# A change to a kernel

A Trainium2 kernel in raw Bass. Each change is traced through the code before it is run; then its result is given, and at the end why.

## The inputs

The reference program's inputs, by name, type and shape:

~~~text
L0_attn_a_x: float32 [16, 512, 256]
L0_attn_a_Wq: float32 [256, 256]
L0_attn_a_bq: float32 [256]
L0_attn_a_Wk: float32 [256, 256]
L0_attn_a_bk: float32 [256]
L0_attn_a_Wv: float32 [256, 256]
L0_attn_a_bv: float32 [256]
L0_attn_a_Wo: float32 [256, 256]
L0_attn_a_bo: float32 [256]
L0_attn_b_Wqkv: float32 [256, 768]
L0_attn_b_Wout: float32 [256, 256]
L0_attn_b_bout: float32 [256]
L0_ffn_w_gate: int32 [768, 256]
L0_ffn_w_up: int32 [768, 256]
L0_ffn_w_down: int32 [256, 768]
~~~

## The kernel

This version passes the check below. Parts that the changes do not touch are left out, as marked.

~~~python
import numpy as np
import concourse.bass as bass
from concourse import mybir
from concourse.alu_op_type import AluOpType as ALU
from contextlib import ExitStack
F32, F32R = mybir.dt.float32, mybir.dt.float32r
F16, BF16, I32 = mybir.dt.float16, mybir.dt.bfloat16, mybir.dt.int32
ACT = mybir.ActivationFunctionType
AX = mybir.AxisListType
SEQS, S, D = 16, 512, 256
HEADS, DH = 16, 16
HID = 768
P = 128
NT, KT, FT = S // P, D // P, HID // P
GROUPS = 4
HALF, GLOBALS = 32, 4
MASKED = -1e30
EPS = 1e-5
SM_SCALE = float(DH) ** -0.5
DEQUANT = float(np.float32(1.0 / 127.0))
EXACT = 2048.0
HB = S // 2 // NT
ROWS, MAX_ROWS = 3 * DH, 2
MAX_SCALE = 2.0 ** 15
Q_PARTS, K_PARTS = (0, 1, 0), (0, 0, 1)
def head(j, c):
    return HEADS // 2 * (c // 2) + 2 * j + c % 2
def window(t, half):
    first = t * P + half * HB - HALF
    a, b = max(first, 0), min(first + P, S)
# ... lines 31 to 35 left out
PAIRS_A, PAIRS_D, PAIRS_N = 1 + 2 * GROUPS, HEADS * NT // 2, GROUPS * NU_B // 2
UNITS = {"A": 2 * PAIRS_A, "D": 2 * PAIRS_D, "N": 2 * PAIRS_N}
USES = {"A": GROUPS, "B": 3 * GROUPS}
RING = 8
LAG = {"A": 0, "B": 2, "VB": 2, "RB": 2, "PA": 0, "VA": 0, "OB": 3, "OA": 1, "F2": 3, "F1": 1, "PB": 1, "NA": -1}
ORDER = ("VB", "RB", "PA", "VA", "OB", "OA", "F2", "F1", "PB", "NA")
LNS, FS, OS, PS = ("F2", "F1", "PB", "NA"), ("F2", "F1"), ("OB", "OA"), ("PA", "PB")
GU = {"VB": 2, "RB": 4, "PA": 6, "VA": 2, "OB": 2, "OA": 2, "F2": 2 + 2 * FT, "F1": 2 + 2 * FT, "PB": 6}
DU = {"F2": 2, "F1": 2}
FIRST, STEADY = 3, 12
AT = {
    "A1": (31.31, 2.63), "MM": 54.89, "TM": 57.28, "MX": 54.98, "GM": 65.44, "A2": (65.67, 65.85, 6.32),
    "AV": (75.37, 91.17, 105.67, 118.37), "AT": (77.26, 94.86, 104.91, 117.68), "AO": (81.66, 90.99, 99.16, 115.64),
    "AD": 121.18, "AR": 123.12, "AW": 124,
    "D": (11.64, 40.59, 54.33, 98.75), "DS": (1.84, 1.75, 2, 1.92), "N": (29.63, 52.93, 77.82, 114.22), "NS": (1.89, 2.31, 2.08, 1.07),
    "CM": (1.98, 2.37, 3.64, 1.4),
    "BV": (35.73, 39.16, 42.98, 60.87, 62.44, 67.27, 85.89, 92.1, 92.71, 122.5, 123.78, 0),
    "BT": (46.48, 67.47, 98.07, 4.16), "BO": (54.46, 71.14, 87.11, 6.72), "DT": 114.67, "BR": 109.74, "BW": 119.4,
    "UL": (1.22, 8.37, 38.52, 58.75), "RL": (16.91, 28.84, 53.59, 69.46),
    "VB": (0, 1.02), "VBC": (0.86, 0.95), "VA": (20.95, 21.08), "VAC": (19.92, 23.5), "GW": 31.06, "GL": 36.84,
    "W": (2.46, 4.59, 4.68, 4.7), "W1": (1.94, 4.22, 4.7, 8.3), "W2": (0, 1.12, 10.38, 15.73),
    "PA": (13.66, 14.37, 17.08, 19.2), "PA1": (13.33, 14.73, 16.32, 18.4), "PA2": (13.25, 14.13, 19.17, 19.19),
    "PB": (122.21, 122.78, 123.24, 123.24), "PB1": (118.2, 118.99, 121.32, 123.69), "PB2": (118.57, 121.21, 121.32, 123.31),
    "SL": (17.63, 25.57, 30.38, 34.32),
    "XL": 11.2, "BI": 17.28, "OR": (3.03, 13.42), "OL": (8.48, 16.33),
    "OB": (14.75, 15.17, 15.94, 16.46, 18.29, 18.44, 21.09, 23.11, 28.27, 29.14),
    "OA": (28.72, 28.97, 30.85, 31.88, 32.01, 32.16, 34.54, 34.7, 35.12, 36.13),
    "F2N": (29.95, 31.33, 33.04, 33.25, 34.28, 35.83), "F1N": (40.51, 42.59, 47.17, 48.82, 53.31, 57),
    "PBN": (107.02, 107.55, 109.59, 110.84, 110.91, 110.96), "NAN": (112.2, 117.76, 119.45, 122.13, 122.51, 123.41),
    "PAX": (9.67, 11.03), "F2X": (38.97, 38.22), "F1X": (70.33, 71.69), "PBX": (116.66, 111.32),
    "F2": (39.57, 45.36, 50.44, 56.21, 59.23, 62.66), "F1": (72.2, 76.3, 82.15, 90.52, 94.89, 98.89),
    "FU": (2.1, 1.93), "FH": (2.32, 1.44), "FI": (3.71, 4.2), "FJ": (5, 4.35), "FD": (8.23, 8.84),
    "F2E": (58.97, 73.17), "F1E": (94.25, 105.68),
    "XS": 72.51, "XA": 79.93, "XO": 100.23, "XB": 123.32,
}
def places():
    at = []
    def put(place, kind, n=0, block=None):
        at.append((place, kind, n, block))
    def puts(name, kind, block):
        for n, place in enumerate(AT[name]):
            put(place, kind, n, block)
# ... lines 78 to 80 left out
    for kind in ("MM", "TM", "MX", "GM", "AD", "AR", "AW"):
        put(AT[kind], kind, 0, "A")
    for kind in ("AV", "AT", "AO"):
        puts(kind, kind, "A")
# ... lines 85 to 90 left out
    for kind in ("BV", "BT", "BO"):
        for n, place in enumerate(AT[kind]):
            put(place, kind, n, "OB" if n == len(AT[kind]) - 1 else "B")
    for kind in ("DT", "BR", "BW"):
        put(AT[kind], kind, 0, "B")
    puts("UL", "UL", "B"), puts("RL", "RL", "B")
    for block in ("VB", "VA"):
        puts(block, "V", block), puts(block + "C", "VC", block)
    put(AT["GW"], "GW", 0, "VA"), put(AT["GL"], "GL", 0, "VA")
    for kind in ("W", "W1", "W2"):
        puts(kind, kind, "RB")
    for block in PS:
        for kind in ("", "1", "2"):
            puts(block + kind, "T" + kind, block)
    puts("SL", "SL", "PA")
    put(AT["XL"], "XL", 0, "OA"), put(AT["BI"], "BI", 0, "OA")
    for n, block in enumerate(OS):
        put(AT["OR"][n], "OR", 0, block), put(AT["OL"][n], "OL", 0, block)
        for i, kind in enumerate(("OM", "OH", "OW", "O", "OX")):
            for u in range(2):
                put(AT[block][2 * i + u], kind, u, block)
    for block in LNS:
        for i, place in enumerate(AT[block + "N"]):
            put(place, f"N{i}", 0, block)
    for block in ("PA", "F2", "F1", "PB"):
        put(AT[block + "X"][0], "X", 0, block), put(AT[block + "X"][1], "X1", 0, block)
    for n, block in enumerate(FS):
        for i, place in enumerate(AT[block]):
            for kind in "GUHIJD":
                put(place + (AT["F" + kind][n] if kind != "G" else 0), kind, i, block)
        puts(block + "E", "E", block)
    put(AT["XS"], "XS", 0, "F2"), put(AT["XA"], "XA", 0, "NA"), put(AT["XO"], "XO", 0, "PB"), put(AT["XB"], "XB", 0, "B")
    return sorted(at, key=lambda place: place[0])
# ... lines 124 to 126 left out
class Count:
# ... lines 128 to 133 left out
    def at(self, turn):
        return self.const + self.per * turn if isinstance(turn, int) or not self.per else turn * self.per + self.const
    @property
    def some(self):
        return self.const > 0
class Slot:
    def __init__(self, k, per):
        self.k, self.per = k, per
        self.seq = {b: Count(k - lag, per) for b, lag in LAG.items()}
# ... lines 143 to 146 left out
    def before(self, block, at=None):
# ... lines 148 to 151 left out
    def gu(self, block):
        return self.total(GU, block)
# ... lines 154 to 161 left out
    def ln(self, block):
        return self.last().ln("NA") if block == "PA" else self.nth(LNS, block)
# ... lines 164 to 166 left out
    def staged(self, kind, j, back=0):
# ... lines 168 to 174 left out
    at = s.items.index((kind, n)) - 2
# ... lines 176 to 179 left out
def spread(ap, n):
    return bass.AP(tensor=ap.tensor, offset=ap.offset, ap=[list(x) for x in ap.ap] + [[0, n]])
def build(nc, x_in, Wq, bq, Wk, bk, Wv, bv, Wo, bo, Wqkv, Wout, bout, w_gate, w_up, w_down,
# ... lines 183 to 187 left out
    v_scr = nc.dram_tensor("v_scr", (HEADS * GLOBALS, HEADS, DH + 1), F32).ap()
    o_scr = {b: nc.dram_tensor(f"o_scr_{b}", (GROUPS, P, S), F32).ap() for b in "AB"}
    r_scr = {b: nc.dram_tensor(f"r_scr_{b}", (GROUPS * 4, S), F32).ap() for b in "AB"}
    x_scr = nc.dram_tensor("x_scr", (SEQS, P, NT, D), F32).ap()
    ctx = ExitStack()
    with ctx:
# ... lines 194 to 206 left out
        cos = sb("cos", [P, S], F32)
        sin = sb("sin", [P, S], F32)
        band = [sb(f"band{i}", [P, S], BF16) for i in range(2)]
# ... lines 210 to 231 left out
        xT = [[sb(f"xT{b}{i}", [P, KT, S], F32R) for i in range(2)] for b in range(2)]
        XT_OF = {"F2": xT[0], "F1": xT[1], "PA": xT[0], "PB": xT[1], "VA": xT[0], "VB": xT[1]}
# ... lines 234 to 239 left out
        src_a = sb("src_a", [P, 2, 2, KT, S], F16)
        src_b = sb("src_b", [P, 2, 2, 2, KT, S], F16)
        pack_a = sb("pack_a", [P, GROUPS, 2, KT, S], F16)
        pack_b = sb("pack_b", [P, 2, 2, 2, KT, S], F16)
        v_aug = {b: sb(f"v_aug_{b}", [P, NT, HEADS, DH + 1], F32) for b in "AB"}
        v_glob = sb("v_glob", [P, HEADS, DH + 1], F32)
# ... lines 246 to 250 left out
        ntopT = sb("ntopT", [2 * HEADS, S], F16)
        ntop_glob = sb("ntop_glob", [2 * HEADS, HEADS, GLOBALS], F16)
        probs_gk = sb("probs_gk", [P, S], F32)
        probs_gq = sb("probs_gq", [P, NT, HEADS, GLOBALS], F32)
        probs = {b: sb(f"probs_{b}", [P, RING, S], F32) for b in "AB"}
# ... lines 256 to 258 left out
        o_raw = [sb(f"o_raw{i}", [P, S], F32) for i in range(2)]
        on = xn[:, :, :].rearrange("p t n -> p (t n)").rearrange("p (u s) -> p u s", u=KT)
        rden_on = sb("rden_on", [P, KT, S], F32)
        tmp = sb("tmp", [P, 4, S], F32)
        h = [sb(f"h{i}", [P, 2, S], F32R) for i in range(2)]
        s_bank = [ctx.enter_context(nc.psum_tensor(f"s_bank{i}", [P, S], F32)) for i in range(4)]
        o_bank = ctx.enter_context(nc.psum_tensor("o_bank", [P, S], F32))
        gu_bank = [ctx.enter_context(nc.psum_tensor(f"gu_bank{i}", [P, S], F32)) for i in range(2)]
        d_bank = ctx.enter_context(nc.psum_tensor("d_bank", [P, S], F32))
# ... lines 268 to 280 left out
        a_packed = [sem(f"a_packed{j}") for j in range(GROUPS)]
        u_packed = [sem(f"u_packed{j}") for j in range(GROUPS)]
        r_packed = [sem(f"r_packed{j}") for j in range(GROUPS)]
# ... lines 284 to 295 left out
        a_scores = sem("a_scores")
# ... lines 297 to 325 left out
        gu_taken = sem("gu_taken")
# ... lines 327 to 344 left out
        def stage(tile, at, *shape):
            a = tile[:, at:at + int(np.prod(shape))]
            names = "abc"[:len(shape)]
            return a.rearrange(f"p ({' '.join(names)}) -> p {' '.join(names)}", **dict(zip(names, shape)))
        st_b = pack_b[:, :, :, :, :, :].rearrange("p a b c d s -> p (a b c d s)").bitcast(F32)
        st_a = pack_a[:, :, :, :, :].rearrange("p a b c s -> p (a b c s)").bitcast(F32)
# ... lines 351 to 358 left out
        st2 = src_b[:, :, :, :, :, :].rearrange("p a b c d s -> p (a b c d s)").bitcast(F32)
        st_gT = st2[:, 0:KT * HID].rearrange("p (k n) -> p k n", k=KT)
        st_uT = st2[:, KT * HID:2 * KT * HID].rearrange("p (k n) -> p k n", k=KT)
        all_banks = [b[:, :] for b in s_bank] + [o_bank[:, :]] + [b[:, :] for b in gu_bank] + [d_bank[:, :]]
        NW, NC, NSPLIT, NBANKS = 12, 15, 4, 15
        def tokens(bank):
            return bank[:, :].rearrange("p (t n) -> p t n", n=D)
        def score_bank(s, kind, n, e=0):
# ... lines 367 to 372 stand in the diff
            for st_w, w in zip(st_qkv + [st_o], (Wq, Wk, Wv, Wo)):
                sp.dma_start(st_w, w.rearrange("(t p) n -> p t n", p=P)).then_inc(w_in, 16)
            sp.dma_start(st_bqkv, Wqkv.rearrange("(t p) n -> p t n", p=P)).then_inc(w_in, 16)
            for n, w in enumerate((w_gate, w_up, w_down)):
                rows = w.shape[0] // P
                dst = st_f32[n].bitcast(I32).rearrange("p (t n) -> p t n", t=rows)
                sp.dma_start(dst, w.rearrange("(t p) n -> p t n", p=P)).then_inc(w_in, 16)
            for jj in range(2):
                for c2 in range(2):
                    rows = Wout.rearrange("(c u j r) n -> c j r u n", c=2, u=2, j=2)[c2, jj]
                    first = 4 * DH * jj + 2 * DH * c2
                    sp.dma_start(st_brows[first:first + 2 * DH], rows).then_inc(w_in, 16)
            for dst, a in ((cos, cos_in), (sin, sin_in), (eye, eye_in), (swap, swap_in), (strip, strip_in)):
                sp.dma_start(dst[:, :], a).then_inc(c_in, 16)
# ... lines 387 to 392 left out
            for n, b in enumerate((bq, bk)):
                sp.dma_start(qk_bias[:, 2 * n:2 * n + 2], b.rearrange("(t p) -> p t", p=P),
                             allow_slow_non_contiguous=True).then_inc(c_in, 16)
            for dst, b in ((v_bias, bv), (o_bias[0], bo), (o_bias[1], bout)):
                sp.dma_start(dst[:, :], b.partition_broadcast(P)).then_inc(c_in, 16)
            sp.dma_start(v_scr.rearrange("a h d -> a (h d)"), v_fill_in).then_inc(fills_in, 16)
            for n, (dst, a) in enumerate(((w_g, st_gT), (w_u, st_uT), (w_d, st_dT))):
                sp.wait_ge(w_staged, (4, 8, 11)[n])
                sp.dma_start(dst[:, :, :].bitcast(F32), a).then_inc(w_raw, 16)
            sp.wait_ge(w_flag, 3)
            for e in range(2):
# ... lines 404 to 425 stand in the diff
                if j == 0 and rotated:
                    sp.wait_ge(rot_ready, ((seq + 1) * 4).at(turn))
                elif j == 0:
                    sp.wait_ge(gu_taken, (s.last().gu("PB") + 6).at(turn))
                if j >= 2:
                    sp.wait_ge(scores, (seq * units + units // GROUPS * (j - 1)).at(turn))
                elif seq.some:
# ... lines 433 to 439 stand in the diff
                    for n in range(MAX_ROWS):
                        row = HB * e + ROWS + n
                        for tile in range(KT):
                            first = HEADS * n + HEADS // 2 * tile
                            sp.dma_start(pack_a[row:row + 1, :, 0, tile, :], ntopT[first + e:first + HEADS // 2:2, :]).then_inc(ntop_in, 16)
            def store_global_values(s, turn):
                seq = s.seq["VA"]
                sp.wait_ge(gu_taken, (s.gu("VA") + 1).at(turn))
                if seq.some:
                    sp.wait_ge(v_glob_in, (seq * 16).at(turn))
                step = (DH + 1) * HEADS
                blocks_of = bass.AP(tensor=v_scr.tensor, offset=v_scr.offset,
                                    ap=[[step, GLOBALS], [GLOBALS * step + DH + 1, HEADS], [1, DH + 1]])
                sp.dma_start(blocks_of, v_aug["A"][0:GLOBALS, 0, :, :]).then_inc(v_glob_out, 16)
            def load_global_values(s, turn):
                seq = s.seq["VA"]
                sp.wait_ge(v_glob_out, ((seq + 1) * 16).at(turn))
                if seq.some:
                    sp.wait_ge(a_used, (seq * USES["A"]).at(turn))
                width = HEADS * (DH + 1)
                twice = bass.AP(tensor=v_scr.tensor, offset=v_scr.offset, ap=[[0, 2], [width, HEADS * GLOBALS], [1, width]])
# ... lines 461 to 472 left out
            def load_reciprocals(s, o, turn):
                kind = o[1]
                sp.wait_ge(rden_out[kind], ((s.seq[o] + 1) * 16).at(turn))
                if s.nth(OS, o).some:
                    sp.wait_ge(on_scaled, (s.nth(OS, o) * KT).at(turn))
                for u in range(KT):
                    rows = r_scr[kind][8 * u:8 * u + 8]
                    sp.dma_start(rden_on[:, u, :], bass.AP(tensor=rows.tensor, offset=rows.offset, ap=[[S, 8], [0, DH], [1, S]]))\
# ... lines 481 to 485 left out
            def load_outputs(s, o, turn):
                kind = o[1]
                if s.nth(OS, o).some:
# ... lines 489 to 492 left out
                for u in range(KT):
                    rows = o_scr[kind].rearrange("(u j) (c r) s -> u (j c) r s", u=2, c=4)[u, :, 0:DH]
                    sp.dma_start(on[:, u, :], rows).then_inc(on_in, 16)
            def load_denominators(s, turn):
                seq = s.seq["A"]
                if seq.some:
                    sp.wait_ge(rden_ready["A"], seq.at(turn))
                all_stored(s, "A", turn)
                rows = o_scr["A"].rearrange("j (c r) s -> (j c) r s", c=4)[:, DH, :]
                sp.dma_start(den_a[:, :], rows).then_inc(den_a_in, 16)
            def slot(s, turn):
                for _, kind, n, block in PLACES:
# ... lines 505 to 525 left out
                    elif kind == "SL":
                        load_a(s, n, turn)
                    elif kind in ("UL", "RL"):
                        load_b(s, block, int(kind == "RL"), n, turn)
                    elif kind == "XS":
                        sp.wait_ge(d_taken, (s.d("F2") + 2).at(turn))
                        sp.dma_start(out[bass.ds(s.seq["F2"].at(turn), 1)].rearrange("a (t p) n -> p (a t) n", p=P), x2[:, :, :])\
                            .then_inc(x_stored, 16)
                    elif kind == "XA":
                        if s.here["F2"]:
                            sp.wait_ge(x_stored, ((s.seq["F2"] + 1) * 16).at(turn))
                        elif s.seq["NA"].some:
                            sp.wait_ge(xn_ready, (s.nth(LNS, "VB") * NT).at(turn))
                        sp.dma_start(x2[:, :, :], x_in[bass.ds(s.seq["NA"].at(turn), 1)].rearrange("a (t p) n -> p (a t) n", p=P))\
                            .then_inc(x2_new, 16)
                    elif kind == "XB":
# ... lines 542 to 546 left out
                        sp.dma_start(x2[:, :, :], x_scr[bass.ds(s.seq["B"].at(turn), 1)].rearrange("a p t n -> p (a t) n")).then_inc(x2_in, 16)
                    elif kind == "XO":
                        sp.wait_ge(x1_done, (s.seq["PB"] + 1).at(turn))
                        sp.dma_start(x_scr[bass.ds(s.seq["PB"].at(turn), 1)].rearrange("a p t n -> p (a t) n"), x1[:, :, :]).then_inc(x1_out, 16)
                    elif kind == "XL":
                        if s.here["RB"]:
                            sp.wait_ge(rot_sum, ((s.seq["RB"] + 1) * 4).at(turn))
                        sp.dma_start(x1[:, :, :], x_in[bass.ds(s.seq["OA"].at(turn), 1)].rearrange("a (t p) n -> p (a t) n", p=P))\
# ... lines 555 to 563 left out
        def _(pe):
# ... lines 565 to 580 left out
            for n, bank in enumerate(banks):
# ... lines 582 to 595 left out
            def pair_free(s, kind, n, turn):
# ... lines 597 to 601 left out
                if kind == "A1":
                    pe.wait_ge(a1_taken, (a * UNITS["A"] + 2 * (n + 1)).at(turn))
                elif kind == "TM":
                    pe.wait_ge(ntopT_ready, (a + 1).at(turn))
                elif kind == "A2":
                    pe.wait_ge(a_exp, (a * UNITS["A"] + 2 * (n + 1)).at(turn))
                elif kind == "AV":
                    pe.wait_ge(o_taken, (o.take("A", n)[0] + 1).at(turn))
                elif kind == "D":
                    pe.wait_ge(den_exp, (b * UNITS["D"] + 2 * (n + 1)).at(turn))
                elif kind == "DT":
                    pe.wait_ge(rden_ready["B"], (b + 1).at(turn))
                else:
                    pe.wait_ge(b_exp, (b * UNITS["N"] + 2 * (n + 1)).at(turn))
            def split_passes(lhs, rhs):
                return ((lhs[0], rhs[0]), (lhs[1], rhs[0]), (lhs[0], rhs[1]))
            def eye_of(e):
                return eye_bf[HB * e:HB * e + HB, HB * e:HB * e + HB]
            def rows_of(mask, e, half):
                return mask[e != half][HB * e:HB * e + HB, :]
            def a_near(s, kind, p):
# ... lines 623 to 625 left out
                rows = ROWS + MAX_ROWS * by_key
                bank = [score_bank(s, kind, p, e) for e in range(2)]
                pe.sem_inc(pair_open, 1)
                for half in range(2):
                    for e in range(2):
                        pe.matmul(bank[e][HB * half:HB * half + HB, :], eye_of(e), rows_of(band, e, half), start=True, stop=False,
                                  tile_position=(HB * e, HB * half), skip_group_check=True)
                for t in range(NT):
                    for half in range(2):
                        col, a, b = window(t, half)
                        k0 = t * P + half * HB
                        for e in range(2):
                            r = slice(HB * e, HB * e + rows)
                            last = pe.matmul(bank[e][HB * half:HB * half + HB, col:col + b - a], pack_a[r, j, stat, tile, k0:k0 + HB],
                                             pack_a[r, j, moving, tile, a:b], start=False, stop=True,
                                             tile_position=(HB * e, HB * half), skip_group_check=True)
                            if t == NT - 1 and half:
                                last.then_inc(a_scores if by_key else a1_scores, 1)
            def products(stationary, moving):
                return ((stationary[0], moving[0]), (stationary[1], moving[0]), (stationary[0], moving[1]))
            def a_far_first(s):
                bank = score_bank(s, "A1", 0)
                for t in range(NT):
                    for tile in range(KT):
                        c0 = (t * KT + tile) * 32
                        q = [src_a[:, 0, part, tile, t * P:(t + 1) * P] for part in range(2)]
                        k = [blocks[:, 1, part, tile, :, :].rearrange("p h g -> p (h g)") for part in range(2)]
                        for i, (a, b) in enumerate(products(q, k)):
# ... lines 654 to 656 left out
                for i in range(3):
                    for tile in range(KT):
                        q = [blocks[:, 0, part, tile, :, :].rearrange("p h g -> p (h g)") for part in range(2)]
                        k = [src_a[:, 1, part, tile, :] for part in range(2)]
# ... lines 661 to 664 left out
            def a_far_second(s, turn):
                bank = score_bank(s, "A2", 0)
                for i in range(3):
                    for n in range(2 * KT):
                        tile = n % KT
                        k = [blocks[:, 1, part, tile, :, :].rearrange("p h g -> p (h g)") for part in range(2)]
                        q = [src_a[:, 0, part, tile, GLOBALS:] for part in range(2)]
# ... lines 672 to 674 left out
                pe.matmul(bank[:, GLOBALS:], sel[:, :], ntopT[:, GLOBALS:], start=False, stop=True,
                          skip_group_check=True).then_inc(a_scores, 1)
                bank = score_bank(s, "A2", 0, 1)
                for t in range(NT):
                    for tile in range(KT):
                        c0 = (t * KT + tile) * 32
                        k = [src_a[:, 1, part, tile, t * P:(t + 1) * P] for part in range(2)]
                        q = [blocks[:, 0, part, tile, :, :].rearrange("p h g -> p (h g)") for part in range(2)]
                        for i, (a, b) in enumerate(products(k, q)):
# ... lines 684 to 689 left out
                last.then_inc(a_scores, 1)
            def a_pair(s, kind, p, turn):
# ... lines 692 to 699 left out
                else:
                    if kind == "A1" and p % 2:
                        pe.wait_ge(a_packed[p // 2], ((seq + 1) * 96).at(turn))
# ... lines 703 to 715 left out
            def a_values(s, j, turn):
# ... lines 717 to 719 left out
                if j == 0:
                    pe.wait_ge(v_glob_in, ((seq + 1) * 16).at(turn))
                    pe.wait_ge(gu_taken, (s.gu("VA") + 2).at(turn))
                pe.wait_ge(a_exp, (seq * UNITS["A"] + (2 + 4 * (j + 1))).at(turn))
# ... lines 724 to 733 left out
                for t in range(NT):
                    for c in range(4):
                        for half in range(2):
                            r = slice(HB * half, HB * half + HB)
                            col, a, b = window(t, half)
                            last = pe.matmul(bank[half][32 * c:32 * c + DH + 1, a:b], v[r, t, head(j, c), :],
                                             probs["A"][r, (4 * j + c) % RING, col:col + b - a], start=False, stop=True,
                                             tile_position=(HB * half, 32 * c), skip_group_check=True)
                last.then_inc(a_used, 1)
            def den_pair(s, q, turn):
                j, tile, t = q // 8, q // NT % KT, q % NT
                if q % 8 == 0:
                    pe.wait_ge(u_packed[j], ((s.seq["B"] + 1) * 96).at(turn))
                pair_free(s, "D", q, turn)
                for e in range(2):
                    r = slice(HB * e, HB * e + ROWS)
                    pe.matmul(score_bank(s, "D", q, e)[:, :], pack_b[r, j % 2, 0, 0, tile, t * P:(t + 1) * P],
                              pack_b[r, j % 2, 0, 1, tile, :], start=True, stop=True, tile_position=(HB * e, 0)).then_inc(den_scores, 1)
            def turn_denominators(s, turn):
                pe.wait_ge(den_exp, ((s.seq["B"] + 1) * UNITS["D"]).at(turn))
# ... lines 754 to 756 left out
            def b_pair(s, p, turn):
                j, n = divmod(2 * p, NU_B)
                if n == 0:
                    pe.wait_ge(r_packed[j], ((s.seq["B"] + 1) * 96).at(turn))
# ... lines 761 to 763 left out
                for i in range(pieces):
                    for e in range(2):
                        c, t, c0 = UNITS_B[n + e][i]
                        r, tile = slice(HB * e, HB * e + ROWS), c // 2
                        last = pe.matmul(bank[e][:, c0:c0 + S - t * P], pack_b[r, j % 2, 1, 1, tile, t * P:(t + 1) * P],
                                         pack_b[r, j % 2, 1, 0, tile, t * P:S], start=i == 0, stop=True, tile_position=(HB * e, 0),
# ... lines 770 to 772 left out
            def b_values(s, block, j, batch, turn):
                seq = s.seq[block]
                if batch == 0:
                    if j or s.here["OB"]:
                        pe.wait_ge(o_taken, (s.take("B", (j - 1) % GROUPS)[0] + 1).at(turn))
                    if j == 0:
                        pe.wait_ge(gu_taken, (s.gu("VB") + 2).at(turn))
                pe.wait_ge(b_masked, (seq * PAIRS_N + (j * NU_B + BATCH_B[batch][-1] + 1) // 2).at(turn))
                pieces = [(t, c, n, c0) for n in BATCH_B[batch] for c, t, c0 in UNITS_B[n]]
                for t, c, n, c0 in sorted(pieces):
                    last = pe.matmul(o_bank[32 * c:32 * c + DH, t * P:S], v_aug["B"][:, t, head(j, c), 0:DH],
                                     probs["B"][:, (j * NU_B + n) % RING, c0:c0 + S - t * P], start=t == 0, stop=t == 2,
                                     tile_position=(0, 32 * c), skip_group_check=True)
                last.then_inc(b_used, 1)
            def gu(s, block, k, turn):
                count = s.gu(block) + (k - 1)
                if count.some:
                    pe.wait_ge(gu_taken, count.at(turn))
                return gu_bank[k % 2]
            def v_step(s, block, half, turn):
                w, given = wa_v if block == "VA" else wb_v, XT_OF[block]
                bank = tokens(gu(s, block, half, turn))
                for t in (2 * half, 2 * half + 1):
                    for k in range(KT):
                        for i, (a, b) in enumerate(split_passes(given, w)):
# ... lines 798 to 801 left out
            def o_step(s, block, half, turn):
                w = wa_o if block == "OA" else wb_o
                bank = tokens(gu(s, block, half, turn))
                for u in range(KT):
                    if half == 0:
                        pe.wait_ge(on_ready, (s.nth(OS, block) * KT + (u + 1)).at(turn))
                    for t in (2 * half, 2 * half + 1):
                        for i, (a, b) in enumerate(split_passes(h, w)):
# ... lines 810 to 813 left out
            def turn_x(s, block, turn):
                banks = [gu(s, block, k, turn) for k in range(KT)]
# ... lines 816 to 823 left out
            def x_there(s, block, part, k, turn):
                if part:
                    pe.wait_ge(gu_taken, (s.gu(block) + (k + 1)).at(turn))
                else:
                    pe.wait_ge(xT_high, (s.ln(block) * KT + (k + 1)).at(turn))
            def ffn_up(s, block, i, up, part, turn, exact):
                w, given = w_u if up else w_g, XT_OF[block][part]
                half, pair = divmod(i, FT // 2)
                if part == 0:
                    gu(s, block, 2 + 2 * i + up, turn)
                for k in range(KT):
                    if i == 0 and not up:
                        x_there(s, block, part, k, turn)
                    for f in range(2):
                        c = (2 * pair + f) * P
                        last = pe.matmul(gu_bank[up][:, f * D:(f + 1) * D], plain(w[:, k, c:c + P], exact),
                                         plain(given[:, k, half * D:(half + 1) * D], exact),
# ... lines 841 to 843 left out
            def ffn_down(s, block, i, turn, exact):
                half, pair = divmod(i, FT // 2)
                bank = tokens(d_bank)
                if pair == 0 and (s.d(block) + half).some:
# ... lines 848 to 857 left out
            def qk_step(s, block, n, turn):
                w, given = wa_qk if block == "PA" else wb_qk, XT_OF[block]
                bank = gu(s, block, 2 + n, turn)
                for i, (part, w_part) in enumerate(((0, w[0]), (0, w[1]), (1, w[0]))):
                    for k in range(KT):
                        if n == 0 and i != 1:
                            x_there(s, block, part, k, turn)
                        last = pe.matmul(bank[:, :], w_part[:, k, n * P:(n + 1) * P], given[part][:, k, :],
                                         start=k == 0 and i == 0, stop=k == KT - 1 and i == 2)
                last.then_inc(gu_ready, 1)
            def swap_step(s, n, turn):
                bank = gu(s, "RB", n, turn)
                pe.wait_ge(*rot_taken(s.last(), n, turn))
                for i in range(2):
                    last = pe.matmul(bank[:, :], swap[:, :], src_b[:, 0, n // 2, i, n % 2, :], start=i == 0, stop=i == 1)
# ... lines 873 to 922 left out
        def _(act):
            def a_exponential(s, u, turn):
                seq, bank = s.seq["A"], score_bank(s, "A2", u // 2, u % 2)
                if u == 0 and seq.some:
                    act.wait_ge(a_used, (seq * USES["A"]).at(turn))
                act.wait_ge(a_scores, (seq * UNITS["A"] + (u + 1)).at(turn))
                if u == 0:
                    dst, given = probs_gk[:, GLOBALS:], bank[:, GLOBALS:]
                elif u == 1:
                    dst, given = probs_gq[:, :, :, :].rearrange("p t h g -> p (t h g)"), bank[:, 0:NT * HEADS * GLOBALS]
                else:
# ... lines 934 to 936 left out
                    dst, given = probs["A"][:, n % RING, :], bank[:, :]
                act.activation(dst, given, ACT.Exp, scale=SM_SCALE).then_inc(a_exp, 1)
            def b_exponential(s, n, turn):
                seq = s.seq["B"]
                old = n - RING
                j, i = divmod(old % UNITS["N"], NU_B)
                if old >= 0 or seq.some:
                    before = seq if old >= 0 else seq + -1
                    act.wait_ge(b_used, (before * USES["B"] + (3 * j + i // 4 + 1)).at(turn))
                act.wait_ge(b_scores, (seq * UNITS["N"] + (n + 1)).at(turn))
                act.activation(probs["B"][:, n % RING, :], score_bank(s, "N", n // 2, n % 2)[:, :], ACT.Exp, scale=SM_SCALE)\
                    .then_inc(b_exp, 1)
            def den_exponential(s, u, turn):
                q, e = divmod(u, 2)
                j, tile, t = q // 8, q // NT % KT, q % NT
                if u == 0 and s.seq["B"].some:
                    act.wait_ge(den_turned, s.seq["B"].at(turn))
                act.wait_ge(den_scores, (s.seq["B"] * UNITS["D"] + (u + 1)).at(turn))
# ... lines 955 to 960 left out
            def a_take_half(s, j, turn):
                at = s.take("A", j)[1]
                if s.staged("A", j).some:
# ... lines 964 to 966 left out
            def x_high(s, block, turn):
                for k in range(KT):
                    act.wait_ge(gu_ready, (s.gu(block) + (k + 1)).at(turn))
                    act.activation(XT_OF[block][0][:, k, :], gu_bank[k][:, :], ACT.Copy).then_inc(xT_high, 1)
            def half_tanh(s, block, i, turn):
                f = s.nth(FS, block) * FT
                if i == 0:
                    rotated = s.before("RB", block) * 4
                    if rotated.some:
                        act.wait_ge(rot_ready, rotated.at(turn))
                if (f + (i - 1)).some:
                    act.wait_ge(h_ready, (f + (i - 1)).at(turn))
                act.wait_ge(gu_ready, (s.gu(block) + (3 + 2 * i)).at(turn))
                act.activation(tmp[:, i % 2, :], gu_bank[0][:, :], ACT.Tanh, scale=0.5 * DEQUANT).then_inc(tanh_ready, 1)
            def qk_step(s, block, n, turn):
                seq = s.seq[block]
                if block == "PA":
                    if n == 0 and seq.some:
                        act.wait_ge(a_scores, ((seq + -1) * UNITS["A"] + 2).at(turn))
                    act.wait_ge(gu_ready, (s.gu(block) + (3 + n)).at(turn))
                    act.activation(src_a[:, n // 2, 0, n % 2, :], gu_bank[n % 2][:, :], ACT.Identity, bias=qk_bias[:, n:n + 1])\
                        .then_inc(qk_high, 1)
                else:
                    if n == 0 and seq.some:
                        for packed in u_packed:
# ... lines 992 to 997 stand in the diff
                    for packed in r_packed:
                        act.wait_ge(packed, (seq * 96).at(turn))
                act.wait_ge(rot_sum, (seq * 4 + (n + 1)).at(turn))
                act.activation(src_b[:, 1, n // 2, 0, n % 2, :], tmp[:, n, :], ACT.Copy).then_inc(rot_high, 1)
            def slot(s, turn):
                for _, kind, n, block in PLACES:
# ... lines 1004 to 1015 left out
                    elif kind == "N":
                        b_exponential(s, 2 * n, turn)
                        b_exponential(s, 2 * n + 1, turn)
                    elif kind == "X":
                        x_high(s, block, turn)
                    elif kind == "U":
# ... lines 1022 to 1027 stand in the diff
                act.wait_ge(w_turned, n + 1)
                bank, m = all_banks[n % len(all_banks)], n - NSPLIT
                if m < 8:
                    dst, k, half = (st_gT, st_uT)[m // 4], m // 2 % 2, m % 2
                    act.activation(dst[:, k, half * 3 * P:(half + 1) * 3 * P], bank[:, 0:3 * P], ACT.Copy).then_inc(w_staged, 1)
                else:
                    f = 2 * (m - 8)
# ... lines 1035 to 1044 left out
        def _(dve):
# ... lines 1046 to 1054 left out
            for t in range(KT):
                for c2 in range(2):
                    dst = st_ocols[:, t, :].rearrange("p (u j c r) -> p u j c r", u=2, j=2, c=2)[:, :, :, c2, :]
                    a = st_o[:, t, :].rearrange("p (c u j r) -> p c u j r", c=2, u=2, j=2)[:, c2, :, :, :]
                    last = dve.tensor_copy(dst, a)
# ... lines 1060 to 1063 left out
            for n, a in enumerate(st_f32):
# ... lines 1065 to 1081 left out
            def a_maxima(s, u, turn):
                bank = score_bank(s, "A1", u // 2, u % 2)
                if u == 0:
                    dst = top_near[:, :, :].rearrange("p t h -> p (t h)")
                    a = bank[:, 0:NT * HEADS * GLOBALS].rearrange("p (a b) -> p a b", b=GLOBALS)
                elif u == 1:
                    dst, a = top_glob[:, :], bank[0:HEADS * GLOBALS, :]
                else:
                    j, c = divmod(u - 2, 4)
                    dst, a = top[:, 0:NT, head(j, c)], bank[:, :].rearrange("p (a b) -> p a b", b=P)
                dve.wait_ge(a1_scores, (s.seq["A"] * UNITS["A"] + (u + 1)).at(turn))
                dve.reduce_max(dst, a, AX.X).then_inc(a1_taken, 1)
            def minus_maxima(s, turn):
                seq = s.seq["A"]
                dve.wait_ge(a1_taken, ((seq + 1) * UNITS["A"]).at(turn))
                if not seq.some:
# ... lines 1098 to 1105 left out
            def a_reciprocals(s, turn):
                dve.wait_ge(den_a_in, ((s.seq["A"] + 1) * 16).at(turn))
                if s.seq["A"].some:
                    dve.wait_ge(rden_out["A"], (s.seq["A"] * 16).at(turn))
                dve.reciprocal(rden["A"][:, :], den_a[:, :]).then_inc(rden_ready["A"], 1)
            def b_reciprocals(s, turn):
                if s.seq["B"].some:
# ... lines 1113 to 1115 left out
            def take_out(s, kind, block, j, turn):
# ... lines 1117 to 1121 left out
                if s.staged(kind, j).some:
# ... lines 1123 to 1136 left out
            def o_added(s, block, half, turn):
# ... lines 1138 to 1142 left out
                dve.wait_ge(gu_ready, (s.gu(block) + (half + 1)).at(turn))
                dve.tensor_tensor(xs, xs, tokens(gu_bank[half]), ALU.add).then_inc(gu_taken, 1)
            def normalise(s, block, part, turn):
                ln, xs = s.ln(block), X_OF[block]
                if part == 0:
# ... lines 1148 to 1151 left out
                    else:
                        dve.wait_ge(gu_taken, (s.gu("OB" if block == "F2" else "OA") + 2).at(turn))
# ... lines 1154 to 1176 left out
            def x_low(s, block, turn):
                given = XT_OF[block]
                for k in range(KT):
                    dve.wait_ge(xT_high, (s.ln(block) * KT + (k + 1)).at(turn))
                    dve.tensor_tensor(given[1][:, k, :], gu_bank[k][:, :], given[0][:, k, :].bitcast(F32), ALU.subtract)\
                        .then_inc(gu_taken, 1)
            def gate(s, block, i, turn):
                t = tmp[:, i % 2, :]
                dve.wait_ge(tanh_ready, (s.nth(FS, block) * FT + (i + 1)).at(turn))
                dve.scalar_tensor_tensor(t, t, 1.0, gu_bank[0][:, :], ALU.add, ALU.mult).then_inc(gu_taken, 1)
            def hidden(s, block, i, turn):
                t = tmp[:, i % 2, :]
                dve.wait_ge(gu_taken, (s.gu(block) + (3 + 2 * i)).at(turn))
                dve.wait_ge(gu_ready, (s.gu(block) + (4 + 2 * i)).at(turn))
                dve.tensor_tensor(t, t, gu_bank[1][:, :], ALU.mult).then_inc(gu_taken, 1)
            def h_split(s, block, i, turn):
                f = s.nth(FS, block)
                dve.wait_ge(gu_taken, (s.gu(block) + (4 + 2 * i)).at(turn))
                half, pair = divmod((i - 2) % FT, FT // 2)
                old = f if i >= 2 else f + -1
                if i >= 2 or f.some:
# ... lines 1198 to 1213 left out
            def qk_step(s, block, n, turn):
                dve.wait_ge(qk_high, (s.nth(PS, block) * 4 + (n + 1)).at(turn))
                if block == "PA":
                    hi, lo = src_a[:, n // 2, 0, n % 2, :], src_a[:, n // 2, 1, n % 2, :]
                    dve.scalar_tensor_tensor(lo, gu_bank[n % 2][:, :], qk_bias[:, n:n + 1], hi, ALU.add, ALU.subtract)\
                        .then_inc(gu_taken, 1)
                    return
                hi, lo = src_b[:, 0, n // 2, 0, n % 2, :], src_b[:, 0, n // 2, 1, n % 2, :]
# ... lines 1222 to 1224 left out
                dve.tensor_tensor(tmp[:, n, :], gu_bank[n % 2][:, :], cos[:, :], ALU.mult).then_inc(gu_taken, 1)
            def swap_step(s, n, turn):
                dve.wait_ge(gu_ready, (s.gu("RB") + (n + 1)).at(turn))
# ... lines 1228 to 1231 left out
                dve.tensor_tensor(turned[:, n % 2, :], gu_bank[n % 2][:, :], sin[:, :], ALU.mult).then_inc(gu_taken, 1)
            def v_taken(s, block, half, turn):
                kind = block[1]
                seq, v = s.seq[block], v_aug[kind]
                if half == 0 and seq.some:
# ... lines 1237 to 1239 left out
                dve.wait_ge(gu_ready, (s.gu(block) + (half + 1)).at(turn))
                for t in (2 * half, 2 * half + 1):
                    dst = v[:, t, :, 0:DH]
                    a = tokens(gu_bank[half])[:, t % 2, :].rearrange("p (h d) -> p h d", h=HEADS)
                    if kind == "A":
                        ins = dve.tensor_tensor(dst, a, v_bias[:, :].rearrange("p (h d) -> p h d", h=HEADS), ALU.add)
                    else:
                        ins = dve.tensor_copy(dst, a)
                ins.then_inc(gu_taken, 1)
# ... lines 1249 to 1298 left out
        def _(pool):
# ... lines 1300 to 1326 left out
            def rotate(s, n, turn):
                pool.wait_ge(gu_taken, (s.gu("RB") + (n + 1)).at(turn))
# ... lines 1329 to 1332 left out
            def mask_pair(s, p, turn):
                pool.wait_ge(b_exp, (s.seq["B"] * UNITS["N"] + 2 * (p + 1)).at(turn))
# ... lines 1335 to 1340 left out
            def global_blocks(s, turn):
                pool.wait_ge(gu_taken, (s.gu("PA") + 6).at(turn))
                if s.seq["PA"].some:
                    pool.wait_ge(a_scores, ((s.seq["PA"] + -1) * UNITS["A"] + 2).at(turn))
                given = src_a[:, :, :, :, 0:GLOBALS].rearrange("p a b c g -> p (a b c) g")
                given = bass.AP(tensor=given.tensor, offset=given.offset,
# ... lines 1347 to 1352 left out
            def global_maxima(s, turn):
                pool.wait_ge(ntopT_ready, (s.seq["A"] + 1).at(turn))
                given = ntopT[:, 0:GLOBALS]
                given = bass.AP(tensor=given.tensor, offset=given.offset, ap=[list(given.ap[0]), [0, HEADS], list(given.ap[1])])
                pool.tensor_tensor(ntop_glob[:, :, :], given, spread(own_column, GLOBALS), ALU.mult).then_inc(ntop_glob_ready, 1)
# ... lines 1358 to 1381 left out
def shape_constants():
# ... lines 1383 to 1389 left out
    rows = r + P * np.arange(NT)[None, :]
# ... lines 1391 to 1408 left out
_INS = ["L0_attn_a_x", "L0_attn_a_Wq", "L0_attn_a_bq", "L0_attn_a_Wk", "L0_attn_a_bk", "L0_attn_a_Wv", "L0_attn_a_bv",
        "L0_attn_a_Wo", "L0_attn_a_bo", "L0_attn_b_Wqkv", "L0_attn_b_Wout", "L0_attn_b_bout", "L0_ffn_w_gate",
        "L0_ffn_w_up", "L0_ffn_w_down"]
def kernel(**inputs):
# ... lines 1413 to 1418 left out
    given = {n: _np.ascontiguousarray(inputs[n]) for n in _INS}
# ... lines 1420 to 1426 left out
~~~

## The check

Each version is built for the chip and then run in the instruction-level simulator with its race detector on. The run must end, and the outputs must be finite and agree with the reference within bounds. A version can fail by a data race, a semaphore race, a deadlock, NaN or inf, wrong values, a read of memory that it has not written, or a refusal by the build. The simulator fills memory that was never written with NaN and refuses most reads of bytes that still belong to an earlier tile.

## Change 1, to the kernel above

~~~diff
--- before.py
+++ after.py
@@ -367,6 +367,12 @@
             return s_bank[2 * ring(s, kind, n) + e]
         def rot_taken(s, n, turn):
             return gu_taken, (s.gu("PB") + (3 + n)).at(turn)
+        def pack_part(dst, given, j, n, e):
+            q, k = Q_PARTS[n], K_PARTS[n]
+            rows = given[2 * DH * j + DH * e:2 * DH * j + DH * e + DH, 0, q, :, :]
+            size, r = KT * S, HB * e + DH * n
+            rows = bass.AP(tensor=rows.tensor, offset=rows.offset, ap=[list(rows.ap[0]), [(2 + k - q) * size, 2], [1, size]])
+            return dst[r:r + DH].rearrange("p q t s -> p q (t s)"), rows
         block = ctx.enter_context(nc.Block())
         @block.sync
         def _(sp):
@@ -404,22 +410,14 @@
                 rows = pack_a[HB * e + ROWS:HB * e + HB, :, :, :, :].rearrange("p j q t s -> p j (q t s)")
                 sp.dma_start(rows, a_fill_in[e]).then_inc(fills_in, 16)
             sp.wait_ge(fills_in, 48)
-            def load_pack(dst, given, j, packed):
-                for n, (q, k) in enumerate(zip(Q_PARTS, K_PARTS)):
-                    for e in range(2):
-                        rows = given[2 * DH * j + DH * e:2 * DH * j + DH * e + DH, 0, q, :, :]
-                        size = KT * S
-                        rows = bass.AP(tensor=rows.tensor, offset=rows.offset,
-                                       ap=[list(rows.ap[0]), [(2 + k - q) * size, 2], [1, size]])
-                        r = HB * e + DH * n
-                        sp.dma_start(dst[r:r + DH].rearrange("p q t s -> p q (t s)"), rows).then_inc(packed, 16)
             def load_a(s, j, turn):
                 seq = s.seq["PA"]
                 if j == 0:
                     sp.wait_ge(gu_taken, (s.gu("PA") + 6).at(turn))
                 if seq.some:
                     sp.wait_ge(a_scores, ((seq + -1) * UNITS["A"] + (2 + 4 * (j + 1))).at(turn))
-                load_pack(pack_a[:, j], src_a, j, a_packed[j])
+                for n in range(3):
+                    sp.dma_start(*pack_part(pack_a[:, j], src_a, j, n, 0)).then_inc(a_packed[j], 16)
             def load_b(s, block, rotated, j, turn):
                 seq = s.seq[block]
                 scores, units = ((den_scores, UNITS["D"]), (b_scores, UNITS["N"]))[rotated]
@@ -433,7 +431,10 @@
                     sp.wait_ge(scores, ((seq + -1) * units + units // GROUPS * (j + 3)).at(turn))
                 elif j == 0 and not rotated:
                     sp.wait_ge(wb_split, 1)
-                load_pack(pack_b[:, j % 2, rotated], src_b[:, rotated], j, (u_packed, r_packed)[rotated][j])
+                for n in range(3):
+                    for e in range(2):
+                        sp.dma_start(*pack_part(pack_b[:, j % 2, rotated], src_b[:, rotated], j, n, e))\
+                            .then_inc((u_packed, r_packed)[rotated][j], 16)
             def load_maxima(s, turn):
                 sp.wait_ge(ntopT_ready, (s.seq["A"] + 1).at(turn))
                 for e in range(2):
@@ -992,6 +993,14 @@
                             act.wait_ge(packed, (seq * 96).at(turn))
                     act.wait_ge(gu_ready, (s.gu(block) + (3 + n)).at(turn))
                     act.activation(src_b[:, 0, n // 2, 0, n % 2, :], gu_bank[n % 2][:, :], ACT.Copy).then_inc(qk_high, 1)
+            def load_a(s, j, turn):
+                seq = s.seq["PA"]
+                if j == 0:
+                    act.wait_ge(gu_taken, (s.gu("PA") + 6).at(turn))
+                if seq.some:
+                    act.wait_ge(a_scores, ((seq + -1) * UNITS["A"] + (2 + 4 * (j + 1))).at(turn))
+                for n in range(3):
+                    act.dma_start(*pack_part(pack_a[:, j], src_a, j, n, 1)).then_inc(a_packed[j], 16)
             def rot_high_step(s, n, turn):
                 seq = s.seq["RB"]
                 if n == 0 and seq.some:
@@ -1022,6 +1031,8 @@
                         half_tanh(s, block, n, turn)
                     elif kind == "T1":
                         qk_step(s, block, n, turn)
+                    elif kind == "SL":
+                        load_a(s, n, turn)
                     elif kind == "W2":
                         rot_high_step(s, n, turn)
             for n in range(NSPLIT, NBANKS):
~~~

### Trace

1. The hunks in order.
   - Hunk 1 adds `pack_part(dst, given, j, n, e)`. It builds the destination view and source AP of one packing DMA, with offset by `Q_PARTS` and `K_PARTS`.
   - Hunk 2 removes `load_pack`. SP's `load_a` now issues only the e=0 copies into `pack_a`, three per j, each adding 16 to `a_packed[j]`.
   - Hunk 3 makes `load_b` issue its six copies through `pack_part`, on `u_packed` or `r_packed`.
   - Hunk 4 adds a `load_a` on ACT. It has the same two waits and issues the three e=1 copies.
   - Hunk 5 makes ACT's `slot` call `load_a` at kind `SL`.

2. Do the addresses in `pack_part` match the old ones? For n=0: q=0, k=0, r=64e, part stride 2*size. For n=1: q=1, k=0, rows start at part 1, stride (2+0-1)=1 size, r=64e+16. For n=2: q=0, k=1, stride 3 sizes, r=64e+32. The source rows are 32j+16e to 32j+16e+16, at most 112 to 128 for j=3, e=1. `size` is 2*512=1024 elements. These are the removed lines' expressions unchanged. The destination is 16 partitions by 2 by 1024 fp16, and so is the source. No cast occurs, so an HWDGE queue may carry it; the Trainium skill's DMA page lets SP and ACT both issue plain copies. The addresses agree.

3. Does `load_b` keep its total? The loops give n in 0..2 and e in 0..1, six copies of 16, which is 96. PE waits `(s.seq["B"] + 1) * 96` on `u_packed[j]` and `r_packed[j]`. The count holds, and the waits before the loop are unchanged context.

4. Does `a_packed[j]` still reach its value, and only with all six copies? SP gives 48 and ACT gives 48, so 96 per sequence. PE waits `(seq + 1) * 96` at A1 with odd p. A copy for sequence 1 could fill in for a late one of sequence 0 only if either queue ran ahead. Both issue sequence 1's copies after `a_scores >= 0*18 + 2 + 4*(j+1)`, and those second-pass scores come after PE's `a_packed` wait for sequence 0. So the two queues cannot mix increments of two sequences, and the shared semaphore is sound.

5. Are the e=1 copies ordered against other writers of `pack_a`? They write partitions 64 to 111. The fill for e=1 and the maxima rows are at 112 to 127, which are disjoint. `pack_a` also backs `st_a`, a staging area. SP passes `w_flag` 3 before its first pack, while ACT shows no such wait. ACT's copy does wait for `gu_taken` of PA+6, which comes after PE's and DVE's setup programs. Who last reads `st_a` stands in left-out lines, so this is not settled by them.

6. Where does ACT now stand when it reaches the new wait? Its program walks `PLACES`, sorted by place, as SP's does. The entries for block PA on ACT are:
   - `X` from `"PAX"[0]` at 9.67.
   - `T1` from `"PA1"`: n=0 at 13.33, n=1 at 14.73, n=2 at 16.32, n=3 at 18.4.
   - `SL` from `"SL"`: j=0 at 17.63, j=1 at 25.57, j=2 at 30.38, j=3 at 34.32.

   So ACT's order is T1(0), T1(1), T1(2), SL(0), T1(3). `SL` j=0 comes before the last `qk_step`.

7. What does `SL` j=0 wait for? It is `act.wait_ge(gu_taken, (s.gu("PA") + 6).at(turn))`. `GU["PA"]` is 6: two for the transposed x and four for the q/k steps. Walking DVE in block PA:
   - `x_low` at 11.03 adds two, after `xT_high` from ACT's X at 9.67. That gives PA+2.
   - `qk_step` n=0, 1, 2 (T2 at 13.25, 14.13, 19.17) each wait for `qk_high >= nth*4 + (n+1)` and add one to `gu_taken`. That gives PA+5.
   - `qk_step` n=3 (T2 at 19.19) waits for `qk_high >= nth*4 + 4`, then would give PA+6.

   The only printed incrementers of `qk_high` are ACT's `qk_step` activations, one per T1. After T1(0) to T1(2) it stands at nth*4+3. The fourth comes from T1(3), which is behind SL(0) on ACT's own in-order stream.

8. Could another increment carry `gu_taken` to PA+6 without T2(3)? DVE's next take in `ORDER` is for VA, at `"VAC"` 19.92, which is behind T2(3) at 19.19 on the same engine. The earlier blocks VB (2) and RB (4) come before PA in `ORDER`. RB's DVE steps end by 8.3, and VB's by 0.95, so they are already inside `s.gu("PA")`. The F and O blocks' takes of this slot lie later in place as well. DVE is held at its T2(3) wait, so nothing else of its stream can run, and `gu_taken` stays at PA+5. ACT in turn waits for PA+6.

9. Could the wait be harmless on the first trip? `if j == 0` has no `seq.some` guard. For sequence 0, where no gu work comes before PA, ACT waits for 6 while `gu_taken` is 5 and `qk_high` is 3, one short of the 4 DVE needs. A middle or last trip has the same shape with larger bases. The cycle is met in the first slot with PA.

10. Might ACT go past the wait and issue T1(3) out of order? `wait_ge` is an instruction of ACT's own sequencer stream. The Trainium skill on ScalarE's queue states strict FIFO, so nothing behind the wait starts. The old version had SP alone at this place, and T1(3) was on another engine, so the same threshold was reachable there. Step 5's staging question lies past this point: the first e=1 copy is never issued.

11. Later j on ACT: SL(1) at 25.57 and onward have no `gu_taken` wait, and for seq > 0 they wait for the previous sequence's `a_scores`. They are never reached.

12. Weighing. The addresses, the 96 totals and the shared semaphore hold up. The staging overlap is only partly visible and cannot be met first. The loop ACT SL(0) → `gu_taken` PA+6 → DVE T2(3) → `qk_high` 4 → ACT T1(3), behind SL(0), is certain on every schedule, because place 17.63 sorts before 18.4. The forecast is that ACT, then DVE, then PE and SP stop in the first sequence, and the run does not end.

Verdict before the run: it deadlocks (chance of passing: 3 in 100).

### Result

The version deadlocked.

~~~text
DeadlockException: Deadlock detected!
simulate(): machine quiescent with 49 timeline(s) still parked — deadlock:
  core 0 I-18244: parked on SemWait { wait: SyncWait { sync_type: semaphore, id: 170, ant_name: Some("gu_taken"), wait_mode: sem_ge_imm, wait_value: Some(6), wait_reg: None }, receive_overhead_ns: 4 }
  core 0 I-21311: parked on SemWait { wait: SyncWait { sync_type: semaphore, id: 185, ant_name: Some("qk_high"), wait_mode: sem_ge_imm, wait_value: Some(4), wait_reg: None }, receive_overhead_ns: 7 }
  core 0 I-23787: parked on SemWait { wait: SyncWait { sync_type: semaphore, id: 170, ant_name: Some("gu_taken"), wait_mode: sem_ge_imm, wait_value: Some(6), wait_reg: None }, receive_overhead_ns: 35 }
[cut]
~~~

## Trying a fix

Steps 6 to 8 found this. The three printed waits, `gu_taken` for 6 twice and `qk_high` for 4, fit that loop; the rest is cut. `SL` j=0 must sort behind `T1` n=3; 19.25 also clears `PA`'s and `PA2`'s last places, 19.2 and 19.19.

~~~diff
--- before.py
+++ after.py
@@ -57,5 +57,5 @@
     "PA": (13.66, 14.37, 17.08, 19.2), "PA1": (13.33, 14.73, 16.32, 18.4), "PA2": (13.25, 14.13, 19.17, 19.19),
     "PB": (122.21, 122.78, 123.24, 123.24), "PB1": (118.2, 118.99, 121.32, 123.69), "PB2": (118.57, 121.21, 121.32, 123.31),
-    "SL": (17.63, 25.57, 30.38, 34.32),
+    "SL": (19.25, 25.57, 30.38, 34.32),
     "XL": 11.2, "BI": 17.28, "OR": (3.03, 13.42), "OL": (8.48, 16.33),
     "OB": (14.75, 15.17, 15.94, 16.46, 18.29, 18.44, 21.09, 23.11, 28.27, 29.14),
~~~

ACT now issues `T1` n=3 before it waits for PA+6, so `qk_high` reaches 4 and DVE can supply the sixth take. SP's copies move with it, still ahead of `A1` at 31.31, and all totals stay. The risk is a left-out DVE step before 19.19 that needs later ACT work, or a race on the `st_a` staging. The latter is likely ordered through SP's `XA` load, which follows `w_flag`. Passing is likely. Chance of passing: 86 in 100.

The patched version passed the check.

The run confirms that ACT's first packing step, sorted behind `T1` n=3, ends the deadlock, and that no race appears in the check; the patched version was not run on a chip. It cures the fault. The shared `SL` entry also gives SP's three j=0 copies the later place, though no printed line shows an SP step that they now come behind; an ACT place of its own would leave SP's place as it was. The forecast's step from `w_flag` to `XA` guesses at left-out lines.

## Why change 1 failed

The rule is that a wait at the head of an in-order stream must not need an increment that stands behind it in that stream. It rests on the strict FIFO that the Trainium skill gives for ScalarE; here the sorted order of `PLACES` put the wait ahead of the increment. Before the change SP held this wait, and SP does not produce `qk_high`. A chip would hang too (not run).

The trace in hindsight. The forecast of a deadlock was right. Steps 6 and 7 decided it: the place order 16.32, 17.63, 18.4 and the count PA+5 against a wait for PA+6. Both hold. Step 8 rested partly on left-out lines for the F and O blocks' takes. Step 5 left open whether the e=1 copies reach `pack_a` while `st_a` is still in use, and the failing run never got that far. The patched version issues the same copies on ACT after the same wait, and the check reported no race there.

To carry over. When a waiting step is moved to another engine that runs a sorted list of steps, check whether any increment its threshold counts depends on a later step of that same engine, and compare the two places as numbers.
